# A change to a kernel

A Trainium2 kernel in Tile for eight cores. Each change is traced through the code before it is run; then its result is given, and at the end why.

## The inputs

From the reference program:

~~~python
kernel_name = 'mk_adaln_d1_jaxref_r8_cb290e'
_drawn_inputs = setup_float32
def setup_float32(seed: int=0):
    np.random.seed(seed)
    _w = jnp.asarray
    def _L0_attn_setup():
        import jax, jax.numpy as jnp
        import numpy as np
        B, T, DM = (1, 1024, 128)
        DS, DC, EXP = (16, 4, 2)
        DI = DM * EXP
        key = jax.random.key(0)
        ks = jax.random.split(key, 6)
        sc = lambda k, shape, s: jax.random.normal(k, shape, jnp.float32) * s
        return {'x': jax.random.normal(ks[0], (B, T, DM), jnp.float32), 'W_in': sc(ks[1], (DM, 2 * DI), 0.02), 'conv_w': sc(ks[2], (DI, 1, DC), 0.2), 'conv_b': jnp.zeros((DI,), jnp.float32), 'W_x': sc(ks[3], (DI, 2 * DS + 1), 0.02), 'A_log': jnp.log(jnp.arange(1, DS + 1, dtype=jnp.float32)), 'D': jnp.ones((DI,), jnp.float32), 'W_out': sc(ks[4], (DI, DM), 0.02)}
    _L0_attn_in = _L0_attn_setup()
    def _L0_ffn_setup():
        import jax, jax.numpy as jnp
        import numpy as np
        B, S, D = (4, 256, 128)
        E = 8
        TOPK = 2
        I = 938
        def _swiglu(x, gate_up, down):
            h = jnp.einsum('bsd,fd->bsf', x, gate_up)
            g, u = jnp.split(h, 2, axis=-1)
            return jnp.einsum('bsi,di->bsd', jax.nn.silu(g) * u, down)
        key = jax.random.key(0)
        ks = jax.random.split(key, 6)
        scale = 1.0 / np.sqrt(D)
        return {'hidden_states': jax.random.normal(ks[0], (B, S, D), dtype=jnp.float32), 'gate_weight': jax.random.normal(ks[1], (E, D), dtype=jnp.float32) * scale, 'shared_gate_up': jax.random.normal(ks[2], (2 * I, D), dtype=jnp.float32) * scale, 'shared_down': jax.random.normal(ks[3], (D, I), dtype=jnp.float32) * (1.0 / np.sqrt(I)), 'experts_gate_up': jax.random.normal(ks[4], (E, 2 * I, D), dtype=jnp.float32) * scale, 'experts_down': jax.random.normal(ks[5], (E, D, I), dtype=jnp.float32) * (1.0 / np.sqrt(I))}
    _L0_ffn_in = _L0_ffn_setup()
    _L0_c = _w((lambda *s: np.random.randn(*s).astype(np.float32) * 0.05)(16, 128))
    _L0_wmod = _w((lambda *s: np.random.randn(*s).astype(np.float32) * 0.05)(128, 6 * 128) * 128 ** (-0.5))
    _d = {'L0_attn_x': _L0_attn_in['x'], 'L0_attn_W_in': _L0_attn_in['W_in'], 'L0_attn_conv_w': _L0_attn_in['conv_w'], 'L0_attn_conv_b': _L0_attn_in['conv_b'], 'L0_attn_W_x': _L0_attn_in['W_x'], 'L0_attn_A_log': _L0_attn_in['A_log'], 'L0_attn_D': _L0_attn_in['D'], 'L0_attn_W_out': _L0_attn_in['W_out'], 'L0_ffn_gate_weight': _L0_ffn_in['gate_weight'], 'L0_ffn_shared_gate_up': _L0_ffn_in['shared_gate_up'], 'L0_ffn_shared_down': _L0_ffn_in['shared_down'], 'L0_ffn_experts_gate_up': _L0_ffn_in['experts_gate_up'], 'L0_ffn_experts_down': _L0_ffn_in['experts_down'], 'L0_c': _L0_c, 'L0_wmod': _L0_wmod}
    _x0 = _d['L0_attn_x']
    _d['L0_attn_x'] = jax.random.normal(jax.random.fold_in(jax.random.key(0), 1), (16, 256, 128), dtype=_x0.dtype)
    del _x0
    return _d
def setup_float32(seed=0):
    import zlib
    import numpy as np
    out = dict(_drawn_inputs(seed))
    spreads = {'L0_attn_conv_b': (0.0, 0.1), 'L0_attn_D': (1.0, 0.2)}
    factors = {}
    for name, (base, spread) in spreads.items():
        noise = np.random.default_rng([zlib.crc32(name.encode()), seed]).standard_normal(out[name].shape)
        drawn = base * np.exp(spread * noise) if base else spread * noise
        out[name] = jnp.asarray(drawn.astype(out[name].dtype))
    for name, factor in factors.items():
        out[name] = (out[name] * factor).astype(out[name].dtype)
    return out
def setup_inputs():
    return {k: jnp.asarray(v).astype(jnp.bfloat16) for k, v in setup_float32(0).items()}
~~~

## The kernel

This version passes the check below. Parts that the changes do not touch are left out, as marked.

~~~python
import ml_dtypes
import numpy as np
import concourse.bass as bass
from concourse import mybir
BF = mybir.dt.bfloat16
F32 = mybir.dt.float32
I32 = mybir.dt.int32
ALU = mybir.AluOpType
AF = mybir.ActivationFunctionType
GROUPS = [list(range(8))]
I = 938
NT = 4
EPS = 1e-5
CAP = 96
def input_shard_spec():
    r = ("core_a", "core_b", "hbm")
    return {"L0_attn_x": (r, None, None), "L0_c": (r, None)}
def _consts():
    r = np.arange(128)[:, None]
    t = np.arange(128)[None, :]
    t2 = np.arange(256)[None, :]
    p = np.arange(128)[None, :]
# ... lines 23 to 43 left out
    off, cols, at = {}, [], 0
# ... lines 45 to 50 left out
def kernel(tc, ins, outs):
# ... lines 52 to 56 left out
    CT = cn.shape[1]
    PE, DVE, ACT, POOL, SP = nc.tensor, nc.vector, nc.scalar, nc.gpsimd, nc.sync
    with tc.sbuf_pool(name="w", bufs=1) as wp, tc.sbuf_pool(name="t", bufs=2) as tp, tc.psum_pool(name="ps", bufs=1) as pp:
        def ps(shape, dt, name, tag="b", bufs=6):
            return pp.tile(shape, dt, name=name, tag=tag, bufs=bufs)
        MAN = {mybir.EngineType.PE, mybir.EngineType.DVE, mybir.EngineType.Activation, mybir.EngineType.Pool}
        x_sb = wp.tile([128, 2, 2, 128], BF, name="x_sb")
        cst = wp.tile([128, CT], BF, name="cst")
        crow = wp.tile([2, 128], BF, name="crow")
        rows = wp.tile([13, 128], BF, name="rows")
        sgr = wp.tile([4, 128], BF, name="sgr")
        tails = wp.tile([128, 9, 128], BF, name="tails")
        w_in = wp.tile([128, 512], BF, name="w_in")
        cw = wp.tile([128, 256, 4], BF, name="cw")
        wmod = wp.tile([128, 768], BF, name="wmod")
        w_x = wp.tile([128, 2, 33], BF, name="w_x")
        w_out = wp.tile([128, 2, 128], BF, name="w_out")
# ... lines 74 to 90 left out
        def K(name):
            a, b = off[name]
            return cst[:, a:b]
        guT = wp.tile([128, 8 * 2 * I], BF, name="guT")
        sguT = wp.tile([128, 2 * I], BF, name="sguT")
        dnT = wp.tile([128, 8, 1024], BF, name="dnT")
        sdnT = wp.tile([128, 8, 128], BF, name="sdnT")
# ... lines 98 to 113 left out
        with tc.manual_schedule(engines=MAN):
            zero = wp.tile([128, 512], BF, name="zero")
            DVE.memset(zero[:], 0.0)
            epst = wp.tile([128, 1], F32, name="epst")
            DVE.memset(epst[:], EPS)
            hT = wp.tile([128, 2, 259], BF, name="hT")
            POOL.memset(hT[:, :, 0:3], 0.0)
            halfneg = wp.tile([128, 2], F32, name="halfneg")
            POOL.memset(halfneg[:], -0.5)
            POOL.memset(tails[:, :, 0:86], 0.0)
            pw = pp.tile([128, 512], F32, name="pw", tag="pw", bufs=1)
            def warm(n, cols=512):
                for _ in range(n):
                    PE.matmul(out=pw[:, 0:cols], lhsT=zero[:, 0:128], rhs=zero[:, 0:cols], start=True, stop=True)
            warm(7)
            pr = ps([128, 2], BF, "pr")
            PE.transpose(out=pr[:], in_=crow[:], identity=ident[0:2, 0:2])
            warm(2)
            mv1 = wp.tile([128, NT, 2], F32, name="mv1")
            def stats(srcs, mv, i0):
                sts = []
                for t in srcs:
                    st = tp.tile([128, 6], F32, name="st", bufs=4)
                    DVE.bn_stats(out=st[:], in_=t)
                    sts.append(st)
                for j, st in enumerate(sts):
                    DVE.bn_aggr(out=mv[:, i0 + j, :], in_=st[:])
            rs1 = wp.tile([128, NT], F32, name="rs1")
            ex = wp.tile([128, 2], F32, name="ex")
            sc = wp.tile([128, 2], BF, name="sc")
            wk = wp.tile([128, 4, 256], BF, name="wk")
            xn = wp.tile([128, NT, 128], BF, name="xn")
            pt = [ps([128, 2, 128], BF, f"pt{s}") for s in range(2)]
            for k in range(3):
                POOL.tensor_tensor(out=wk[:, k, :], in0=w_in[:, 0:256], in1=cw[:, :, k], op=ALU.mult)
            zw = wp.tile([128, 256], BF, name="zw")
            POOL.tensor_scalar(out=zw[:], in0=w_in[:, 256:512], scalar1=0.5, scalar2=None, op0=ALU.mult)
            def rstd1(s):
                sl = slice(2 * s, 2 * s + 2)
                ACT.activation(out=rs1[:, sl], in_=mv1[:, sl, 1], func=AF.Ln, bias=epst[:])
                ACT.activation(out=rs1[:, sl], in_=rs1[:, sl], func=AF.Exp, scale=-0.5)
            def norm1(i):
                DVE.tensor_scalar(out=xn[:, i, :], in0=x_sb[:, i // 2, i % 2, :], scalar1=mv1[:, i, 0:1], scalar2=rs1[:, i:i + 1], op0=ALU.subtract, op1=ALU.mult)
                PE.transpose(out=pt[i // 2][:, i % 2, :], in_=xn[:, i, :], identity=ident)
            stats([x_sb[:, 0, i, :] for i in range(2)], mv1, 0)
            rstd1(0)
            stats([x_sb[:, 1, i, :] for i in range(2)], mv1, 2)
            rstd1(1)
            ACT.activation(out=ex[:], in_=pr[:], func=AF.Exp, scale=-1.0)
            ACT.preload_act_table_set("silu_and_others")
            norm1(0)
            norm1(1)
            DVE.tensor_scalar(out=ex[:], in0=ex[:], scalar1=1.0, scalar2=None, op0=ALU.add)
            DVE.reciprocal(out=ex[:], in_=ex[:])
            DVE.tensor_tensor(out=sc[:], in0=ex[:], in1=pr[:], op=ALU.mult)
            pm = ps([128, 4, 2], F32, "pm")
            for k, c0 in enumerate((0, 128, 384, 512)):
                PE.matmul(out=pm[:, k, :], lhsT=wmod[:, c0:c0 + 128], rhs=sc[:], start=True, stop=True)
            norm1(2)
            norm1(3)
            sa = wp.tile([128, 4, 2], F32, name="sa")
            DVE.tensor_copy(out=sa[:, 0::2, :], in_=pm[:, 0::2, :])
            DVE.tensor_scalar(out=sa[:, 1::2, :], in0=pm[:, 1::2, :], scalar1=1.0, scalar2=None, op0=ALU.add)
            gB = wp.tile([128, 2, 2, 128], F32, name="gB")
            wo = wp.tile([128, 2, 2, 128], BF, name="wo")
            graw = wp.tile([128, 2, 2, 128], F32, name="graw")
            sg = wp.tile([128, 2, 2, 128], F32, name="sg")
            pbs = []
            for s in range(2):
                pbs.append(ps([128, 512], F32, "pb"))
                PE.matmul(out=pbs[s][:], lhsT=sc[:, s:s + 1].broadcast_to([128, 128]), rhs=wmod[:, 256:768], start=True, stop=True)
            def gate_sign(eng, gi):
                gr, gs = graw[:, gi, :, :], sg[:, gi, :, :]
                eng.tensor_scalar(out=gs, in0=gr, scalar1=0.0, scalar2=2.0, op0=ALU.is_ge, op1=ALU.mult)
                eng.tensor_scalar(out=gs, in0=gs, scalar1=-1.0, scalar2=None, op0=ALU.add)
                eng.tensor_tensor(out=gr, in0=gr, in1=gs, op=ALU.mult)
            def gate_floor(eng, gi):
                gr, gs = graw[:, gi, :, :], sg[:, gi, :, :]
                eng.tensor_scalar(out=gr, in0=gr, scalar1=0.25, scalar2=None, op0=ALU.max)
                eng.tensor_tensor(out=gB[:, gi, :, :], in0=gr, in1=gs, op=ALU.mult)
            DVE.tensor_scalar(out=hT[:, 0, 3:259].rearrange("d (p a) -> d p a", a=2), in0=pt[0][:].rearrange("d a p -> d p a"), scalar1=sa[:, 1, 0:1], scalar2=sa[:, 0, 0:1], op0=ALU.mult, op1=ALU.add)
            DVE.tensor_tensor(out=wk[:, 3, :], in0=w_in[:, 0:256], in1=cw[:, :, 3], op=ALU.mult)
            ACT.activation(out=hT[:, 1, 3:259].rearrange("d (p a) -> d p a", a=2), in_=pt[1][:].rearrange("d a p -> d p a"), func=AF.Identity, scale=sa[:, 1, 1:2], bias=sa[:, 0, 1:2])
            for gi, c0 in ((0, 0), (1, 384)):
                for s in range(2):
                    ACT.copy(out=graw[:, gi, s, :], in_=pbs[s][:, c0:c0 + 128])
            pr2 = ps([128, 13], BF, "pr2")
            PE.transpose(out=pr2[:], in_=rows[:], identity=ident[0:13, 0:13])
            nA = wp.tile([128, 1], F32, name="nA")
            colv = wp.tile([128, 13], F32, name="colv")
            gwT = wp.tile([128, 8], BF, name="gwT")
            DVE.tensor_copy(out=colv[:], in_=pr2[:, 0:13])
            DVE.tensor_copy(out=gwT[:], in_=pr2[:, 0:8])
            cvb, dvec = colv[:, 8:10], colv[:, 10:12]
            xsT = wp.tile([128, 2, 2, 256], BF, name="xsT")
            szT = [wp.tile([128, 2, 256], BF, name=f"szT{s}") for s in range(2)]
            wbc = wp.tile([128, 2, 2, 8, 16], BF, name="wbc")
            for b in range(2):
                for h in range(2):
                    DVE.tensor_copy(out=wbc[:, h, b, :, :], in_=w_x[:, h, 1 + 16 * b:17 + 16 * b].unsqueeze(1).broadcast_to([128, 8, 16]))
            BCr = [wp.tile([128, 2, 256], BF, name=f"BCr{s}") for s in range(2)]
            pbcs = []
            def conv(s):
                for h in range(2):
                    pc = ps([128, 256], F32, "pc")
                    for k in range(4):
                        PE.matmul(out=pc[:], lhsT=wk[:, k, h * 128:(h + 1) * 128], rhs=hT[:, s, k:k + 256], start=(k == 0), stop=(k == 3))
                    ACT.activation(out=xsT[:, s, h, :], in_=pc[:], func=AF.Silu, bias=cvb[:, h:h + 1])
            def delta(s):
                for a in range(2):
                    i = 2 * s + a
                    for h in range(2):
                        PE.matmul(out=pd[:, i:i + 1], lhsT=xsT[:, s, h, a * 128:(a + 1) * 128], rhs=w_x[:, h, 0:1], start=(h == 0), stop=(h == 1))
            def bc(s):
                pbc = ps([128, 2, 256], F32, f"pbc{s}")
                for b in range(2):
                    for h in range(2):
                        PE.matmul(out=pbc[:, b, :], lhsT=wbc[:, h, b, :, :].rearrange("p a b -> p (a b)"), rhs=xsT[:, s, h, :], start=(h == 0), stop=(h == 1))
                pbcs.append(pbc)
            conv(0)
            conv(1)
            pd = ps([128, NT], F32, "pd")
            bc(0)
            delta(0)
            delta(1)
            bc(1)
            ACT.preload_act_table_set("natural_log_exp_and_others")
            dgD = wp.tile([128, 2, 128], BF, name="dgD")
            for h in range(2):
                DVE.tensor_scalar(out=dgD[:, h, :], in0=ident, scalar1=dvec[:, h:h + 1], scalar2=None, op0=ALU.mult)
            gate_sign(DVE, 0)
            gate_floor(DVE, 0)
            gate_sign(POOL, 1)
            dmin = wp.tile([128, NT], F32, name="dmin")
            DVE.tensor_scalar(out=dmin[:], in0=pd[:], scalar1=30.0, scalar2=None, op0=ALU.min)
            ACT.activation(out=dmin[:], in_=dmin[:], func=AF.Exp)
            ACT.activation(out=dmin[:], in_=dmin[:], func=AF.Ln, bias=1.0)
            ACT.activation(out=nA[:], in_=colv[:, 12:13], func=AF.Exp)
            DVE.tensor_scalar(out=nA[:], in0=nA[:], scalar1=-1.0, scalar2=None, op0=ALU.mult)
            ACT.preload_act_table_set("exp_and_others")
            BC = {(l, s): wp.tile([128, 2, 256], BF, name=f"BC{l}{s}") for l in range(3) for s in range(2)}
            DVE.tensor_copy(out=BCr[0][:], in_=pbcs[0][:])
            pxt = ps([128, NT, 256], BF, "pxt", "a1", 1)
            for i in range(NT):
                for h in range(2):
                    PE.transpose(out=pxt[:, i, h * 128:(h + 1) * 128], in_=xsT[:, i // 2, h, (i % 2) * 128:(i % 2) * 128 + 128], identity=ident)
            warm(2)
            def masked(eng, s, l, b, key):
                eng.tensor_tensor(out=BC[l, s][:, b, :], in0=BCr[s][:, b, :], in1=K(key), op=ALU.mult)
            dl = wp.tile([128, NT], F32, name="dl")
            dlb = wp.tile([128, NT], BF, name="dlb")
            DVE.tensor_tensor(out=dl[:], in0=dmin[:], in1=pd[:], op=ALU.max)
            DVE.tensor_copy(out=dlb[:], in_=dl[:])
            masked(POOL, 0, 2, 1, "c3")
            masked(POOL, 0, 1, 0, "b2")
            LL = wp.tile([128, NT, 256], BF, name="LL")
            l2a = off["l2"][0]
            xsd = wp.tile([128, NT, 256], BF, name="xsd")
            for i in range(2):
                DVE.tensor_scalar(out=LL[:, i, :], in0=cst[:, l2a:l2a + 256], scalar1=dl[:, i:i + 1], scalar2=None, op0=ALU.mult)
            for i in range(2, 4):
                POOL.tensor_tensor(out=LL[:, i, :], in0=cst[:, l2a:l2a + 256], in1=dlb[:, i:i + 1].broadcast_to([128, 256]), op=ALU.mult)
            def gate_w(s):
                POOL.tensor_tensor(out=wo[:, s, :, :], in0=w_out[:], in1=gB[:, 0, s, :].unsqueeze(1).broadcast_to([128, 2, 128]), op=ALU.mult)
            def dB(i):
                return dlb[:, i:i + 1].broadcast_to([128, 128])
            l1 = K("l1")
            pR = ps([128, 2], F32, "pR")
# ... lines 282 to 284 left out
            R1 = wp.tile([128, 2], F32, name="R1")
            DVE.tensor_copy(out=R1[:], in_=pR[:])
            v = {(l, s): wp.tile([128, 256], F32, name=f"v{l}{s}") for l in range(3) for s in range(2)}
            E = {(l, s): wp.tile([128, 256], BF, name=f"E{l}{s}") for l in range(3) for s in range(2)}
            BCS = {(l, s): wp.tile([128, 2, 256], BF, name=f"BCS{l}{s}") for l in range(3) for s in range(2)}
            pv, p12, p3, py, po = {}, {}, {}, {}, {}
            MT = [wp.tile([128, 384], BF, name=f"MT{s}") for s in range(2)]
            t3 = [wp.tile([128, 2, 128], F32, name=f"t3{s}") for s in range(2)]
            yT = [wp.tile([128, 2, 256], BF, name=f"yT{s}") for s in range(2)]
            tz = wp.tile([128, 512], F32, name="tz")
            def cums(s, l):
                if l == 0:
                    pv[0, s] = ps([128, 256], F32, "pv1")
                    PE.matmul(out=pv[0, s][:], lhsT=dB(2 * s), rhs=K("u"), start=True, stop=False)
                    PE.matmul(out=pv[0, s][:, 128:256], lhsT=dB(2 * s + 1), rhs=K("u")[:, 0:128], start=False, stop=True)
                    return
                pv[l, s] = ps([128, 2, 128], F32, f"pv{l + 1}")
                for a in range(2):
                    i = 2 * s + a
                    PE.matmul(out=pv[l, s][:, a, :], lhsT=dB(i), rhs=K(f"m{l + 1}a"), start=True, stop=False)
                    PE.matmul(out=pv[l, s][:, a, :], lhsT=LL[:, i, (l - 1) * 128:l * 128], rhs=K(f"m{l + 1}b"), start=False, stop=True)
            def v0(s):
                DVE.scalar_tensor_tensor(out=v[0, s][:], in0=pv[0, s][:], scalar=R1[:, s:s + 1], in1=K("s1"), op0=ALU.subtract, op1=ALU.mult)
            def absv(l, s):
                ACT.activation(out=v[l, s][:], in_=pv[l, s][:].rearrange("p i b -> p (i b)"), func=AF.Abs)
            def expo(l, s):
                ACT.activation(out=E[l, s][:], in_=v[l, s][:], func=AF.Exp, scale=nA[:])
            def scaled(l, s):
                if l < 2:
                    DVE.tensor_tensor(out=BCS[l, s][:], in0=E[l, s][:].unsqueeze(1).broadcast_to([128, 2, 256]), in1=BC[l, s][:], op=ALU.mult)
                else:
                    DVE.tensor_tensor(out=BCS[2, s][:, 1, :], in0=E[2, s][:], in1=BC[2, s][:, 1, :], op=ALU.mult)
                    DVE.tensor_tensor(out=BCS[2, s][:, 0, :], in0=E[2, s][:], in1=BCr[s][:, 0, :], op=ALU.mult)
            def xscale(i):
                DVE.tensor_scalar(out=xsd[:, i, :], in0=pxt[:, i, :], scalar1=dl[:, i:i + 1], scalar2=None, op0=ALU.mult)
            def bs(l, s, a, b):
                return BCS[l, s][:, 0, a:b]
            def cs(l, s, a, b):
                return BCS[l, s][:, 1, a:b]
            def scores1(s):
                p12[s] = ps([128, 384], F32, f"p12{s}")
                PE.matmul(out=p12[s][:, 0:256], lhsT=bs(0, s, 0, 128), rhs=cs(0, s, 0, 256), start=True, stop=False, skip_group_check=True)
                PE.matmul(out=p12[s][:, 256:384], lhsT=bs(0, s, 128, 256), rhs=cs(0, s, 128, 256), start=False, stop=False, skip_group_check=True)
            def scores3(s):
                p3[s] = ps([128, 2, 128], F32, f"p3{s}")
                for a in range(2):
                    PE.matmul(out=p3[s][:, a, :], lhsT=bs(2, s, a * 128, a * 128 + 128), rhs=cs(2, s, a * 128, a * 128 + 128), start=True, stop=True)
            def zmat(s):
                pz = ps([128, 2, 256], F32, "pz")
                for h in range(2):
                    PE.matmul(out=pz[:, h, :], lhsT=zw[:, h * 128:h * 128 + 128], rhs=hT[:, s, 3:259], start=True, stop=True)
                return pz
            def diag3(s):
                DVE.tensor_tensor(out=t3[s][:], in0=p3[s][:], in1=K("e3").unsqueeze(1).broadcast_to([128, 2, 128]), op=ALU.mult)
            def diag_all(s):
                DVE.tensor_tensor(out=MT[s][:].rearrange("p (a b) -> p a b", b=128)[:, 0::2, :], in0=p12[s][:].rearrange("p (a b) -> p a b", b=128)[:, 0::2, :], in1=t3[s][:], op=ALU.add)
            def level2(s):
                for a in range(2):
                    for b in range(4):
                        c0 = a * 128 + b * 32
                        o0 = 256 * a + b * 32
                        PE.matmul(out=p12[s][b * 32:b * 32 + 32, o0:o0 + 32], lhsT=bs(1, s, c0, c0 + 32), rhs=cs(1, s, c0, c0 + 32), start=False, stop=True, skip_group_check=True, tile_position=(0, 32 * b))
            def skip_term(s):
                py[s] = ps([128, 2, 256], F32, f"py{s}")
                for h in range(2):
                    PE.matmul(out=py[s][:, h, :], lhsT=dgD[:, h, :], rhs=xsT[:, s, h, :], start=True, stop=False, skip_group_check=True)
            def mix(s):
                for h in range(2):
                    hs = slice(h * 128, h * 128 + 128)
                    PE.matmul(out=py[s][:, h, :], lhsT=xsd[:, 2 * s, hs], rhs=MT[s][:, 0:256], start=False, stop=False, skip_group_check=True)
                    PE.matmul(out=py[s][:, h, 128:256], lhsT=xsd[:, 2 * s + 1, hs], rhs=MT[s][:, 256:384], start=False, stop=True, skip_group_check=True)
            def mt_copy(s):
                DVE.tensor_copy(out=MT[s][:, 128:256], in_=p12[s][:, 128:256])
            gate_w(0)
            gate_w(1)
            pix = wp.tile([128, 1], F32, name="pix")
            POOL.tensor_copy(out=pix[:], in_=K("pidx"))
            cums(0, 0)
            cums(0, 2)
            cums(0, 1)
            pz0 = zmat(0)
            v0(0)
            absv(2, 0)
            expo(0, 0)
            masked(DVE, 0, 0, 0, "b1")
            masked(DVE, 0, 0, 1, "c1")
            xscale(0)
            expo(2, 0)
            scaled(0, 0)
            absv(1, 0)
            expo(1, 0)
            scaled(2, 0)
            masked(DVE, 0, 1, 1, "c2")
            ACT.activation(out=tz[:], in_=pz0[:].rearrange("p a b -> p (a b)"), func=AF.Tanh)
            warm(2)
            scores1(0)
            scores3(0)
            skip_term(0)
            ACT.copy(out=BCr[1][:], in_=pbcs[1][:])
            mt_copy(0)
            scaled(1, 0)
            level2(0)
            cums(1, 2)
            cums(1, 1)
            cums(1, 0)
            diag3(0)
            xscale(1)
            diag_all(0)
            for l in (2, 1):
                absv(l, 1)
                expo(l, 1)
            masked(POOL, 1, 2, 1, "c3")
            masked(POOL, 1, 0, 0, "b1")
            masked(POOL, 1, 0, 1, "c1")
            masked(POOL, 1, 1, 0, "b2")
            masked(POOL, 1, 1, 1, "c2")
            DVE.scalar_tensor_tensor(out=szT[0][:].rearrange("p a b -> p (a b)"), in0=tz[:], scalar=1.0, in1=pz0[:].rearrange("p a b -> p (a b)"), op0=ALU.add, op1=ALU.mult)
            mix(0)
            x1 = wp.tile([128, NT, 128], F32, name="x1")
            mv2 = wp.tile([128, NT, 2], F32, name="mv2")
            rs2 = wp.tile([128, NT], F32, name="rs2")
            ve = wp.tile([128, NT], F32, name="ve")
            h2 = wp.tile([128, NT, 128], BF, name="h2")
            h2T = wp.tile([128, 512], BF, name="h2T")
            def gate_mul(s):
                DVE.tensor_tensor(out=yT[s][:], in0=py[s][:], in1=szT[s][:], op=ALU.mult)
            def gate_mm(s):
                po[s] = ps([128, 2, 128], F32, f"po{s}")
                for a in range(2):
                    for h in range(2):
                        PE.matmul(out=po[s][:, a, :], lhsT=yT[s][:, h, a::2], rhs=wo[:, s, h, :], start=(h == 0), stop=(h == 1))
            def resid(s):
                DVE.tensor_tensor(out=x1[:, 2 * s:2 * s + 2, :], in0=po[s][:], in1=x_sb[:, s, :, :], op=ALU.add)
                sts = []
                for a in range(2):
                    st = tp.tile([128, 6], F32, name="st", bufs=4)
                    DVE.bn_stats(out=st[:], in_=x1[:, 2 * s + a, :])
                    sts.append(st)
                return sts
            def rstd2(s, sts):
                sl = slice(2 * s, 2 * s + 2)
                for a in range(2):
                    DVE.bn_aggr(out=mv2[:, 2 * s + a, :], in_=sts[a][:])
                DVE.tensor_scalar(out=ve[:, sl], in0=mv2[:, sl, 1], scalar1=EPS, scalar2=None, op0=ALU.add)
                POOL.tensor_tensor(out=rs2[:, sl], in0=ve[:, sl], in1=halfneg[:], op=ALU.pow)
            def norm2(s):
                for a in range(2):
                    i = 2 * s + a
                    DVE.tensor_scalar(out=h2[:, i, :], in0=x1[:, i, :], scalar1=mv2[:, i, 0:1], scalar2=rs2[:, i:i + 1], op0=ALU.subtract, op1=ALU.mult)
            def norm2T_split(s):
                for a in range(2):
                    i = 2 * s + a
                    ph = ps([128, 128], BF, "ph")
                    PE.transpose(out=ph[:], in_=h2[:, i, :], identity=ident)
                    dst = h2T[:, i * 128:i * 128 + 128]
                    if a == 0:
                        ACT.activation(out=dst, in_=ph[:], func=AF.Identity, scale=sa[:, 3, s:s + 1], bias=sa[:, 2, s:s + 1])
                    else:
                        DVE.tensor_scalar(out=dst, in0=ph[:], scalar1=sa[:, 3, s:s + 1], scalar2=sa[:, 2, s:s + 1], op0=ALU.mult, op1=ALU.add)
            def norm2T(s):
                ph = ps([128, 2, 128], BF, "ph")
                for a in range(2):
                    PE.transpose(out=ph[:, a, :], in_=h2[:, 2 * s + a, :], identity=ident)
                ACT.activation(out=h2T[:, s * 256:s * 256 + 256], in_=ph[:].rearrange("p a b -> p (a b)"), func=AF.Identity, scale=sa[:, 3, s:s + 1], bias=sa[:, 2, s:s + 1])
            gate_mul(0)
            ptl = ps([128, 8, 128], BF, "ptl")
# ... lines 451 to 454 left out
            PE.transpose(out=pts[:, 128:132], in_=sgr[:], identity=ident[0:4, 0:4])
            ACT.copy(out=dnT[:, 7, :], in_=ptl[:].rearrange("p e d -> p (e d)"))
            gate_mm(0)
            v0(1)
            expo(0, 1)
            for i in (2, 3):
                ACT.mul(out=xsd[:, i, :], in_=pxt[:, i, :], mul=dl[:, i:i + 1])
            ACT.preload_act_table_set("silu_and_others")
            st0 = resid(0)
            rstd2(0, st0)
            scaled(2, 1)
            iota6 = wp.tile([128, CAP, 6], BF, name="iota6")
            POOL.tensor_copy(out=iota6[:], in_=K("iota").unsqueeze(2).broadcast_to([128, CAP, 6]))
            gate_floor(POOL, 1)
            scaled(0, 1)
            warm(6)
            scores3(1)
            warm(1, 384)
            scores1(1)
            warm(1, 384)
            norm2(0)
            norm2T_split(0)
            mt_copy(1)
            hs_ = wp.tile([128, 8, 512], BF, name="hs_")
            def shared_up(s, c, fused=True):
                c0 = c * 128 if c < 7 else 810
                t0 = s * 256
                pgu = ps([128, 2, 256], F32, "pgu")
                for k in range(2):
                    PE.matmul(out=pgu[:, k, :], lhsT=sguT[:, k * I + c0:k * I + c0 + 128], rhs=h2T[:, t0:t0 + 256], start=True, stop=True)
                sl = tp.tile([128, 256], BF, name="sl", bufs=4)
                ACT.activation(out=sl[:], in_=pgu[:, 0, :], func=AF.Silu)
                if fused:
                    DVE.tensor_tensor(out=hs_[:, c, t0:t0 + 256], in0=pgu[:, 1, :], in1=sl[:], op=ALU.mult)
                    return
                su = tp.tile([128, 256], BF, name="su", bufs=4)
                ACT.copy(out=su[:], in_=pgu[:, 1, :])
                POOL.tensor_tensor(out=hs_[:, c, t0:t0 + 256], in0=su[:], in1=sl[:], op=ALU.mult)
            def shared_down(i):
                for c in range(8):
                    PE.matmul(out=accs[i // 2][:, i % 2, :], lhsT=hs_[:, c, i * 128:(i + 1) * 128], rhs=sdnT[:, c, :], start=(c == 0 and i % 2 == 0), stop=False, skip_group_check=True)
            m8 = wp.tile([128, NT, 8], F32, name="m8")
            sel = wp.tile([128, NT, 8], BF, name="sel")
            ee = wp.tile([128, NT, 8], F32, name="ee")
            kc = [wp.tile([128, 2, 2, 8], BF, name=f"kc{s}") for s in range(2)]
            k1f = wp.tile([128, NT, 8], F32, name="k1f")
            P = wp.tile([128, NT, CAP, 6], BF, name="P")
            P01 = wp.tile([128, NT, 2, CAP], BF, name="P01")
            XT = [wp.tile([128, 8, CAP], BF, name=f"XT{s}") for s in range(2)]
            pls = []
            def logits(s):
                pls.append(ps([128, 2, 8], F32, "pl"))
                for a in range(2):
                    i = 2 * s + a
                    PE.matmul(out=pls[s][:, a, :], lhsT=h2T[:, i * 128:(i + 1) * 128], rhs=gwT[:], start=True, stop=True)
            def select(s):
                tl = slice(2 * s, 2 * s + 2)
                for a in range(2):
                    DVE.max(out=m8[:, 2 * s + a, :], in_=pls[s][:, a, :])
                DVE.tensor_tensor(out=sel[:, tl, :], in0=pls[s][:], in1=m8[:, tl, 1:2].broadcast_to([128, 2, 8]), op=ALU.is_ge)
                DVE.tensor_tensor(out=ee[:, tl, :], in0=pls[s][:], in1=m8[:, tl, 0:1].broadcast_to([128, 2, 8]), op=ALU.subtract)
            def rank(s):
                tl = slice(2 * s, 2 * s + 2)
                prk = ps([128, 2, 8], F32, "prk")
                PE.matmul(out=prk[:].rearrange("p a b -> p (a b)"), lhsT=K("us"), rhs=sel[:, tl, :].rearrange("p a b -> p (a b)"), start=True, stop=False, skip_group_check=True)
                PE.matmul(out=prk[:, 1, :], lhsT=K("u")[:, 128:256], rhs=sel[:, 2 * s, :], start=False, stop=True, skip_group_check=True)
                DVE.scalar_tensor_tensor(out=k1f[:, tl, :], in0=prk[:], scalar=1.0, in1=sel[:, tl, :], op0=ALU.add, op1=ALU.mult)
            def slots(s):
                tl = slice(2 * s, 2 * s + 2)
                DVE.tensor_copy(out=kc[s][:, 0, :, :], in_=k1f[:, tl, :])
            def onehot01(s, e):
                for a in range(2):
                    i = 2 * s + a
                    DVE.tensor_scalar(out=P01[:, i, e, :], in0=K("iota"), scalar1=k1f[:, i, e:e + 1], scalar2=None, op0=ALU.is_equal)
            def onehot(s):
                for a in range(2):
                    i = 2 * s + a
                    DVE.tensor_tensor(out=P[:, i, :, :], in0=iota6[:], in1=kc[s][:, 0, a, 2:8].unsqueeze(1).broadcast_to([128, CAP, 6]), op=ALU.is_equal)
            def gather01(s, e):
                px = ps([128, CAP], F32, "px")
                for a in range(2):
                    PE.matmul(out=px[:], lhsT=h2[:, 2 * s + a, :], rhs=P01[:, 2 * s + a, e, :], start=(a == 0), stop=(a == 1))
                ACT.activation(out=XT[s][:, e, :], in_=px[:], func=AF.Identity, scale=sa[:, 3, s:s + 1], bias=sa[:, 2, s:s + 1])
            def gather(s, j0, j1, eng):
                px = ps([128, (j1 - j0) * 6], F32, "px")
                for a in range(2):
                    PE.matmul(out=px[:], lhsT=h2[:, 2 * s + a, :], rhs=P[:, 2 * s + a, j0:j1, :].rearrange("p j e -> p (j e)"), start=(a == 0), stop=(a == 1))
                dst = XT[s][:, 2:8, j0:j1].rearrange("d e j -> d j e")
                srcv = px[:].rearrange("d (j e) -> d j e", e=6)
                if eng is ACT:
                    ACT.activation(out=dst, in_=srcv, func=AF.Identity, scale=sa[:, 3, s:s + 1], bias=sa[:, 2, s:s + 1])
                else:
                    DVE.tensor_scalar(out=dst, in0=srcv, scalar1=sa[:, 3, s:s + 1], scalar2=sa[:, 2, s:s + 1], op0=ALU.mult, op1=ALU.add)
            rows_d = [nc.dram_tensor(f"kc_rows{s}", [32, 128], BF) for s in range(2)]
            kcB = [wp.tile([CAP, 2, 2, 8, 128], BF, name=f"kcB{s}") for s in range(2)]
            def rows_out(s):
                pk = ps([32, 128], BF, "pk")
                PE.transpose(out=pk[:], in_=kc[s][:].rearrange("p k a b -> p (k a b)"), identity=ident)
                kT = wp.tile([32, 128], BF, name=f"kT{s}")
                ACT.copy(out=kT[:], in_=pk[:])
                SP.dma_start(out=rows_d[s][:], in_=kT[:])
            def rows_in(s):
                SP.dma_start(out=kcB[s][:].rearrange("p k i e t -> p (k i e t)"), in_=rows_d[s][:].rearrange("(o r) t -> o (r t)", o=1).broadcast_to([CAP, 4096]))
            om = wp.tile([128, 1], BF, name="om")
            omf = wp.tile([1, 1], F32, name="omf")
            flag = wp.tile([1, 1], I32, name="flag")
            en = wp.tile([128, NT, 8], F32, name="en")
            cwt = wp.tile([128, NT, 8], F32, name="cwt")
            zs = wp.tile([128, 2, NT], F32, name="zs")
# ... lines 564 to 578 left out
            def small(n=1):
                for _ in range(n):
                    if chain:
                        chain.pop(0)()
            hhs, PTs, ys = {}, {}, {}
            def up(n, k0, k1):
                s, e = n // 8, n % 8
                if k0 == 0:
                    hhs[n] = tp.tile([128, 8, CAP], BF, name="hh", bufs=3)
                w = k1 - k0
                pg = ps([128, 4, CAP], F32, "pg")
                pu = ps([128, 4, CAP], F32, "pu")
                for t, b in ((pg, 0), (pu, I)):
                    for c in range(k0, k1):
                        c0 = e * 2 * I + b + (c * 128 if c < 7 else 810)
                        PE.matmul(out=t[:, c - k0, :], lhsT=guT[:, c0:c0 + 128], rhs=XT[s][:, e, :], start=True, stop=True)
                sl = tp.tile([128, 4, CAP], BF, name="sle", bufs=3)
                ACT.activation(out=sl[:, 0:w, :], in_=pg[:, 0:w, :], func=AF.Silu)
                DVE.tensor_tensor(out=hhs[n][:, k0:k1, :], in0=pu[:, 0:w, :], in1=sl[:, 0:w, :], op=ALU.mult)
                small(1)
            def down(n):
                s, e = n // 8, n % 8
                small(1)
                py2 = ps([CAP, 128], F32, "py2")
                ys[n] = tp.tile([CAP, 128], BF, name="ye", bufs=12)
                for c in range(8):
                    PE.matmul(out=py2[:], lhsT=hhs[n][:, c, :], rhs=dnT[:, c, e * 128:e * 128 + 128], start=(c == 0), stop=(c == 7))
                ACT.copy(out=ys[n][:], in_=py2[:])
            def onehot_T(n):
                s, e = n // 8, n % 8
                PTs[n] = tp.tile([CAP, 2, 128], BF, name="PT", bufs=12)
                DVE.tensor_scalar(out=PTs[n][:], in0=kcB[s][:, 0, :, e, :], scalar1=pix[0:CAP, :], scalar2=None, op0=ALU.is_equal)
                POOL.tensor_tensor(out=PTs[n][:], in0=PTs[n][:], in1=kcB[s][:, 1, :, e, :], op=ALU.mult)
            def combine(n):
                s, e = n // 8, n % 8
                for a in range(2):
                    PE.matmul(out=accs[s][:, a, :], lhsT=PTs[n][:, a, :], rhs=ys[n][:], start=False, stop=(e == 7), skip_group_check=True)
            fin = [wp.tile([128, 256], BF, name=f"fin{s}") for s in range(2)]
            gate_t = wp.tile([128, 2, 128], F32, name="gate_t")
            def final(s):
                sl2 = slice(2 * s, 2 * s + 2)
                dst = fin[s][:].rearrange("p (a d) -> p a d", a=2)
                DVE.tensor_tensor(out=gate_t[:], in0=accs[s][:], in1=gB[:, 1, s, :].unsqueeze(1).broadcast_to([128, 2, 128]), op=ALU.mult)
                DVE.tensor_tensor(out=dst, in0=gate_t[:], in1=x1[:, sl2, :], op=ALU.add)
            allf = [wp.tile([128, 8, 256], BF, name=f"allf{s}") for s in range(2)]
            def send(cc, s):
                cc.remote_dma_broadcast_einops(allf[s][:], fin[s][:], remote_sem=cc.sems[s], repeat="R p f -> S p R f")
                cc.wait_inc(cc.sems[s], 16, acquire=[allf[s][:]])
                SP.dma_start(out=out_d[s::2].rearrange("r (p a) d -> p r (a d)", a=2), in_=allf[s][:])
            FILL = {1: [(0, 3, False)], 2: [(0, 4, False)], 3: [(0, 5, False)], 4: [(0, 6, False), (0, 7)], 5: [(1, 0, False)], 6: [(1, 1, False)], 7: [(1, 2, False)], 8: [(1, 3)], 9: [(1, 4)], 10: [(1, 5)], 11: [(1, 6)], 12: [(1, 7)]}
            SHARED_DOWN = {9: (0, 1), 13: (2, 3)}
            COMBINE = {9: (0, 1), 10: (2, 3, 4), 11: (5, 6, 7), 13: (8, 9), 14: (10, 11), 15: (12, 13)}
            DISPATCH = {7: (0, 1), 8: (2, 3, 4), 9: (5, 6, 7), 11: (8, 9), 12: (10, 11), 13: (12, 13), 14: (14, 15)}
            def step(n, mid=None):
                up(n, 0, 4)
                if mid:
                    mid()
                if n < 15:
                    up(n, 4, 8)
                else:
                    up(n, 4, 6)
                    down(14)
                    up(n, 6, 8)
                for a in FILL.get(n, ()):
                    shared_up(*a)
                    small(1)
                for i in SHARED_DOWN.get(n, ()):
                    shared_down(i)
                for m in COMBINE.get(n, ()):
                    combine(m)
                if 0 < n < 15:
                    down(n - 1)
                for m in DISPATCH.get(n, ()):
                    onehot_T(m)
                if n == 12:
                    final(0)
            H = CAP // 2
# ... lines 656 to 664 left out
            shared_up(0, 2, False)
            scaled(1, 1)
            level2(1)
            diag3(1)
# ... lines 669 to 673 left out
            pz1 = zmat(1)
            ACT.activation(out=szT[1][:], in_=pz1[:], func=AF.Silu, scale=2.0)
            skip_term(1)
            mix(1)
            gate_mul(1)
            def gather_rest(s):
                gather(s, 0, H, ACT)
                gather(s, H, CAP, (DVE, ACT)[s])
            step(1, lambda: gather_rest(0))
            gate_mm(1)
            ACT.copy(out=sguT[:, 1872:1876], in_=pts[:, 128:132])
# ... lines 685 to 707 left out
            def overflow():
                pom = ps([1, 128], BF, "pom")
                PE.transpose(out=pom[:], in_=om[:], identity=ident)
                DVE.tensor_reduce(out=omf[:], in_=pom[:], axis=mybir.AxisListType.X, op=ALU.max)
                DVE.tensor_scalar(out=flag[:], in0=omf[:], scalar1=float(CAP), scalar2=None, op0=ALU.is_gt)
# ... lines 713 to 717 left out
            with tc.If(flag_v > 0):
                cwo = wp.tile([128, NT, 8], F32, name="cwo")
                for s in range(2):
                    DVE.scalar_tensor_tensor(out=cwo[:, 2 * s:2 * s + 2, :], in0=k1f[:, 2 * s:2 * s + 2, :], scalar=float(CAP), in1=kc[s][:, 1, :, :], op0=ALU.is_gt, op1=ALU.mult)
                hf = wp.tile([128, 8, 512], BF, name="hf")
                slf = wp.tile([128, 512], BF, name="slf")
                tmp = wp.tile([128, 128], F32, name="tmp")
# ... lines 725 to 739 left out
            accs = [pp.tile([128, 2, 128], F32, name=f"acc{s}", tag=("pw", "a1")[s], bufs=1) for s in range(2)]
# ... lines 741 to 754 left out
~~~

## The check

Each version is built for the chip and then run in the instruction-level simulator with its race detector on. The run must end, and the outputs must be finite and agree with the reference within bounds. A version can fail by a data race, a semaphore race, a deadlock, NaN or inf, wrong values, a read of memory that it has not written, or a refusal by the build. The simulator fills memory that was never written with NaN and refuses most reads of bytes that still belong to an earlier tile. Tile gives a tile its slot at its first write; tiles of one tag take their slots in the order in which the code first writes them, while other ready work may be reordered; a deadlock over slots is found when the kernel is built. The race detector takes semaphore waits and drains, with what follows from them, as order. Queue order serves between TensorE's matmuls and transposes, except in the row-tile case below; on another engine it does not order a compute instruction's write after an earlier compute instruction's read, whatever the distance. It also counts as data races, when nothing orders them, two engines on one PSUM bank and 32-partition quadrant, reads included; two matmuls from different row tiles of one tiling mode into one bank and quadrant; and two Pool instructions in which different Q7 cores both read or both write the same 16 partitions, the cores being counted from each operand's start partition. A wait on an engine's compute instruction covers its earlier compute instructions. Most reads of SBUF or PSUM bytes last written under another tensor's name are refused, padding included.

## Change 1, to the kernel above

~~~diff
--- before.py
+++ after.py
@@ -172,6 +172,7 @@
             norm1(2)
             norm1(3)
             sa = wp.tile([128, 4, 2], F32, name="sa")
+            DVE.tensor_tensor(out=wk[:, 3, :], in0=w_in[:, 0:256], in1=cw[:, :, 3], op=ALU.mult)
             DVE.tensor_copy(out=sa[:, 0::2, :], in_=pm[:, 0::2, :])
             DVE.tensor_scalar(out=sa[:, 1::2, :], in0=pm[:, 1::2, :], scalar1=1.0, scalar2=None, op0=ALU.add)
             gB = wp.tile([128, 2, 2, 128], F32, name="gB")
@@ -180,23 +181,23 @@
             sg = wp.tile([128, 2, 2, 128], F32, name="sg")
             pbs = []
             for s in range(2):
-                pbs.append(ps([128, 512], F32, "pb"))
+                pbs.append(ps([128, 512], F32, "pb", *((("a1", 1), ("pw", 1))[s])))
                 PE.matmul(out=pbs[s][:], lhsT=sc[:, s:s + 1].broadcast_to([128, 128]), rhs=wmod[:, 256:768], start=True, stop=True)
-            def gate_sign(eng, gi):
+            def gate_clamp(eng, gi):
                 gr, gs = graw[:, gi, :, :], sg[:, gi, :, :]
-                eng.tensor_scalar(out=gs, in0=gr, scalar1=0.0, scalar2=2.0, op0=ALU.is_ge, op1=ALU.mult)
-                eng.tensor_scalar(out=gs, in0=gs, scalar1=-1.0, scalar2=None, op0=ALU.add)
-                eng.tensor_tensor(out=gr, in0=gr, in1=gs, op=ALU.mult)
-            def gate_floor(eng, gi):
-                gr, gs = graw[:, gi, :, :], sg[:, gi, :, :]
-                eng.tensor_scalar(out=gr, in0=gr, scalar1=0.25, scalar2=None, op0=ALU.max)
-                eng.tensor_tensor(out=gB[:, gi, :, :], in0=gr, in1=gs, op=ALU.mult)
+                return [
+                    lambda: eng.tensor_scalar(out=gs, in0=gr, scalar1=0.0, scalar2=2.0, op0=ALU.is_ge, op1=ALU.mult),
+                    lambda: eng.tensor_scalar(out=gs, in0=gs, scalar1=-1.0, scalar2=None, op0=ALU.add),
+                    lambda: eng.tensor_tensor(out=gr, in0=gr, in1=gs, op=ALU.mult),
+                    lambda: eng.tensor_scalar(out=gr, in0=gr, scalar1=0.25, scalar2=None, op0=ALU.max),
+                    lambda: eng.tensor_tensor(out=gB[:, gi, :, :], in0=gr, in1=gs, op=ALU.mult),
+                ]
             DVE.tensor_scalar(out=hT[:, 0, 3:259].rearrange("d (p a) -> d p a", a=2), in0=pt[0][:].rearrange("d a p -> d p a"), scalar1=sa[:, 1, 0:1], scalar2=sa[:, 0, 0:1], op0=ALU.mult, op1=ALU.add)
-            DVE.tensor_tensor(out=wk[:, 3, :], in0=w_in[:, 0:256], in1=cw[:, :, 3], op=ALU.mult)
             ACT.activation(out=hT[:, 1, 3:259].rearrange("d (p a) -> d p a", a=2), in_=pt[1][:].rearrange("d a p -> d p a"), func=AF.Identity, scale=sa[:, 1, 1:2], bias=sa[:, 0, 1:2])
-            for gi, c0 in ((0, 0), (1, 384)):
+            def gate_copy(gi):
                 for s in range(2):
-                    ACT.copy(out=graw[:, gi, s, :], in_=pbs[s][:, c0:c0 + 128])
+                    ACT.copy(out=graw[:, gi, s, :], in_=pbs[s][:, 384 * gi:384 * gi + 128])
+            gate_copy(0)
             pr2 = ps([128, 13], BF, "pr2")
             PE.transpose(out=pr2[:], in_=rows[:], identity=ident[0:13, 0:13])
             nA = wp.tile([128, 1], F32, name="nA")
@@ -241,18 +242,18 @@
             dgD = wp.tile([128, 2, 128], BF, name="dgD")
             for h in range(2):
                 DVE.tensor_scalar(out=dgD[:, h, :], in0=ident, scalar1=dvec[:, h:h + 1], scalar2=None, op0=ALU.mult)
-            gate_sign(DVE, 0)
-            gate_floor(DVE, 0)
-            gate_sign(POOL, 1)
+            for op in gate_clamp(DVE, 0):
+                op()
+            gate_ops = gate_clamp(POOL, 1)
             dmin = wp.tile([128, NT], F32, name="dmin")
             DVE.tensor_scalar(out=dmin[:], in0=pd[:], scalar1=30.0, scalar2=None, op0=ALU.min)
+            DVE.tensor_copy(out=BCr[0][:], in_=pbcs[0][:])
             ACT.activation(out=dmin[:], in_=dmin[:], func=AF.Exp)
             ACT.activation(out=dmin[:], in_=dmin[:], func=AF.Ln, bias=1.0)
             ACT.activation(out=nA[:], in_=colv[:, 12:13], func=AF.Exp)
-            DVE.tensor_scalar(out=nA[:], in0=nA[:], scalar1=-1.0, scalar2=None, op0=ALU.mult)
+            gate_copy(1)
             ACT.preload_act_table_set("exp_and_others")
             BC = {(l, s): wp.tile([128, 2, 256], BF, name=f"BC{l}{s}") for l in range(3) for s in range(2)}
-            DVE.tensor_copy(out=BCr[0][:], in_=pbcs[0][:])
             pxt = ps([128, NT, 256], BF, "pxt", "a1", 1)
             for i in range(NT):
                 for h in range(2):
@@ -262,10 +263,13 @@
                 eng.tensor_tensor(out=BC[l, s][:, b, :], in0=BCr[s][:, b, :], in1=K(key), op=ALU.mult)
             dl = wp.tile([128, NT], F32, name="dl")
             dlb = wp.tile([128, NT], BF, name="dlb")
+            masked(DVE, 0, 0, 0, "b1")
+            masked(DVE, 0, 0, 1, "c1")
+            masked(POOL, 0, 2, 1, "c3")
+            masked(POOL, 0, 1, 0, "b2")
+            masked(POOL, 0, 1, 1, "c2")
             DVE.tensor_tensor(out=dl[:], in0=dmin[:], in1=pd[:], op=ALU.max)
             DVE.tensor_copy(out=dlb[:], in_=dl[:])
-            masked(POOL, 0, 2, 1, "c3")
-            masked(POOL, 0, 1, 0, "b2")
             LL = wp.tile([128, NT, 256], BF, name="LL")
             l2a = off["l2"][0]
             xsd = wp.tile([128, NT, 256], BF, name="xsd")
@@ -363,32 +367,30 @@
             cums(0, 2)
             cums(0, 1)
             pz0 = zmat(0)
+            DVE.tensor_scalar(out=nA[:], in0=nA[:], scalar1=-1.0, scalar2=None, op0=ALU.mult)
             v0(0)
             absv(2, 0)
+            DVE.tensor_scalar(out=v[1, 0][:], in0=pv[1, 0][:].rearrange("p i b -> p (i b)"), scalar1=0.0, scalar2=None, op0=ALU.abs_max)
             expo(0, 0)
-            masked(DVE, 0, 0, 0, "b1")
-            masked(DVE, 0, 0, 1, "c1")
-            xscale(0)
             expo(2, 0)
+            expo(1, 0)
+            ACT.activation(out=tz[:], in_=pz0[:].rearrange("p a b -> p (a b)"), func=AF.Tanh)
             scaled(0, 0)
-            absv(1, 0)
-            expo(1, 0)
             scaled(2, 0)
-            masked(DVE, 0, 1, 1, "c2")
-            ACT.activation(out=tz[:], in_=pz0[:].rearrange("p a b -> p (a b)"), func=AF.Tanh)
             warm(2)
             scores1(0)
             scores3(0)
             skip_term(0)
+            for i in range(2):
+                ACT.mul(out=xsd[:, i, :], in_=pxt[:, i, :], mul=dl[:, i:i + 1])
             ACT.copy(out=BCr[1][:], in_=pbcs[1][:])
+            scaled(1, 0)
             mt_copy(0)
-            scaled(1, 0)
             level2(0)
             cums(1, 2)
             cums(1, 1)
             cums(1, 0)
             diag3(0)
-            xscale(1)
             diag_all(0)
             for l in (2, 1):
                 absv(l, 1)
@@ -465,7 +467,6 @@
             scaled(2, 1)
             iota6 = wp.tile([128, CAP, 6], BF, name="iota6")
             POOL.tensor_copy(out=iota6[:], in_=K("iota").unsqueeze(2).broadcast_to([128, CAP, 6]))
-            gate_floor(POOL, 1)
             scaled(0, 1)
             warm(6)
             scores3(1)
@@ -630,6 +631,8 @@
             COMBINE = {9: (0, 1), 10: (2, 3, 4), 11: (5, 6, 7), 13: (8, 9), 14: (10, 11), 15: (12, 13)}
             DISPATCH = {7: (0, 1), 8: (2, 3, 4), 9: (5, 6, 7), 11: (8, 9), 12: (10, 11), 13: (12, 13), 14: (14, 15)}
             def step(n, mid=None):
+                if gate_ops and n:
+                    gate_ops.pop(0)()
                 up(n, 0, 4)
                 if mid:
                     mid()
~~~

### Trace

1. The diff, hunk by hunk.
 - The `wk[:, 3, :]` product moves up on VectorE, ahead of the two `sa` instructions.
 - `pbs[0]` leaves tag "b" for tag "a1" with bufs 1, and `pbs[1]` leaves it for tag "pw" with bufs 1. Both are [128, 512] F32, 2048 bytes, one bank.
 - `gate_sign` and `gate_floor` become a list of five closures; `gate_copy(gi)` replaces the copy loop.
 - The gate 0 list runs at once on VectorE. The gate 1 list is kept in `gate_ops`, and `gate_copy(1)` moves down before `pxt`.
 - The `BCr[0]` copy moves up, the negation of `nA` moves down, and five `masked` calls are grouped, with "c2" now on Pool.
 - `v[1, 0]` comes from VectorE with `abs_max`; `xsd` 0 and 1 come from ScalarE; the order of `scaled(1, 0)` and `mt_copy(0)` swaps.
 - `gate_floor(POOL, 1)` goes, and `step` pops one gate closure for n above 0.

2. The moved `wk` product. Its inputs `w_in` and `cw` are loaded weights, and its only reader is `conv`, at k = 3, later in the code. Slices 0 to 2 are written by Pool into other bytes. Closed.

3. `pbs[0]` in "a1". The tag has one slot. In the printed code its users are `pbs[0]`, `pxt` and `accs[1]`, in that order of first write. The write of `pxt` has to wait for the release of `pbs[0]`, whose last readers are the s = 0 copies of `gate_copy(1)`. Does that wait close a cycle? `gate_copy(1)` sits on ScalarE after the Exp and Ln of `dmin`, which need `pd`, and after the Exp of `nA`. `pd` is written by `delta(0)` and `delta(1)`, which stand on TensorE before the `pxt` transposes. ScalarE can therefore reach the copies without `pxt`, and the slot frees. `pxt` is 4 * 256 * 2 = 2048 bytes, so the sizes agree. No cycle through "a1".

4. `pbs[1]` in "pw". The slot's first holder is `pw = pp.tile([128, 512], F32, name="pw", tag="pw", bufs=1)`, first written by `warm(7)`. `warm` closes over that tile: `PE.matmul(out=pw[:, 0:cols], ...)`. Before the `pbs` loop it has written 7 times and then 2 times, so the one slot belongs to `pw` when `PE.matmul(out=pbs[1][:], ...)` asks for it.

5. When does `pw` give the slot up? A release depends on all accessors of the tile, not only on those traced so far. The accessors after the `pbs` loop are all printed: `warm(2)` after the `pxt` transposes, `warm(2)` before `scores1(0)`, `warm(6)` before `scores3(1)`, and `warm(1, 384)` twice after that. The change removes none of them and does not rebind `pw`. The release therefore stands after the last `warm(1, 384)` at the earliest.

6. Can those late warm matmuls run ahead of the `pbs[1]` matmul? Their data need only `zero`, so a free scheduler could hoist them. The section is opened by `with tc.manual_schedule(engines=MAN)`, however, and MAN contains `mybir.EngineType.PE`, so TensorE keeps the written order. The Trainium skill states of the hardware too that matmuls start and complete in program order; only weight loads are pulled ahead. By hand: the `pbs[0]` matmul issues into "a1"; the `pbs[1]` matmul needs the "pw" slot; that slot needs the last `warm(1, 384)`; and that matmul is behind `pbs[1]` on the same engine. The cycle has two members and no data value or timing opens it.

7. Does the old code have the same shape? There the only other printed user of "pw" is `accs[0]`, created near the end, after every printed `warm`. Its wait is on earlier instructions, so the one slot passed cleanly. The new second holder falls in the middle of the first holder's life, which is the difference.

8. Gate 1 ordering. `gate_ops` holds five closures. `step` pops one at each n from 1 to 5, on Pool, in the order is_ge, add, mult, max, mult. `graw[:, 1]` is written by `gate_copy(1)` long before. `gB[:, 1]` is complete at n = 5, and its first printed reader is `final(0)` at n = 12. `gB[:, 0]` is complete before `gate_w(0)`. The lambdas bind `gr` and `gs` per call, so no late binding mixes the gates.

9. `nA`. The Exp writes it on ScalarE. The negation stands before `v0(0)`, and the first reader of the scale is `expo(0, 0)` after it. Sign and order are right.

10. The `masked` group. `BCr[0]` is copied from `pbcs[0]` before all five. The keys b1, c1, c3, b2 and c2 fill the same `BC` slices as before. Pool reads and writes SBUF only, and each operand starts at partition 0, so the Q7 cores keep their own partitions.

11. `v[1, 0]` by `abs_max` with 0.0 gives the absolute value from one PSUM input, which VectorE may take, into an SBUF F32 tile. `expo(1, 0)` follows. For `xsd` 0 and 1, ScalarE reads `pxt` with `dl` as scale, before `mix(0)`; the same form serves 2 and 3. `absv(1, 0)` was its former writer, and no second writer remains.

12. `scaled(1, 0)` before `mt_copy(0)`: `level2(0)` needs both the scaled tile and, for the shared bank of `p12[0]`, the finished copy. Both stand before it in VectorE order, and Tile adds the waits.

13. Weighing. Steps 2, 3 and 8 to 12 close. The slot cycle of steps 4 to 6 holds on every schedule that keeps TensorE's written order, and it is met while slots are assigned, before any value is computed. The forecast is a deadlock over the single "pw" slot, reported at build time: `pbs[1]` waits for a release that its own successors on TensorE must bring about.

Verdict before the run: it deadlocks (chance of passing: 5 in 100).

### Result

The version deadlocked.

~~~text
concourse.bass_interp.DeadlockException: Deadlock detected!
Tile pb_233 (needed by I-234, InstMatmult from kernel.py::185) is waiting for a slot of tag 'pw' of pool 'ps' (bufs=1); all of that tag's slots are held by pw_164.
If the tiles on a line above must be live at the same time, raise bufs= for their tag or give some of them another tag.
Core 0, ins I-238, InstTensorCopy from kernel.py::199 deadlocked waiting for instruction I-234, InstMatmult from kernel.py::185 to complete in instruction I-238
Core 0, ins I-240, InstMatmult from kernel.py::202 deadlocked waiting for instruction I-234, InstMatmult from kernel.py::185 to start in instruction I-240
Core 0, ins I-244, InstTensorCopy from kernel.py::206 deadlocked waiting for instruction I-240, InstMatmult from kernel.py::202 to complete in instruction I-244
Core 0, ins I-245, InstTensorCopy from kernel.py::207 deadlocked waiting for instruction I-244, InstTensorCopy from kernel.py::206 to start in instruction I-245
Core 0, ins I-250, InstTensorCopy from kernel.py::214 deadlocked waiting for instruction I-245, InstTensorCopy from kernel.py::207 to start in instruction I-250
Core 0, ins I-251, InstTensorCopy from kernel.py::214 deadlocked waiting for instruction I-250, InstTensorCopy from kernel.py::214 to start in instruction I-251
Core 0, ins I-252, InstTensorCopy from kernel.py::214 deadlocked waiting for instruction I-251, InstTensorCopy from kernel.py::214 to start in instruction I-252
Core 0, ins I-257, InstMatmult from kernel.py::221 deadlocked waiting for instruction I-240, InstMatmult from kernel.py::202 to start in instruction I-257
Core 0, ins I-258, InstMatmult from kernel.py::221 deadlocked waiting for instruction I-240, InstMatmult from /op
~~~

## Trying a fix

Steps 4 to 6 found this fault: pb_233, needed by matmul I-234, is pbs[1], and pw_164 is the warm tile holding the only slot of tag 'pw'. This repair uses the bank without a second holder; writing into pw itself keeps both gate products outside tag "b".

~~~diff
--- before.py
+++ after.py
@@ -182,5 +182,5 @@
             pbs = []
             for s in range(2):
-                pbs.append(ps([128, 512], F32, "pb", *((("a1", 1), ("pw", 1))[s])))
+                pbs.append(pw if s else ps([128, 512], F32, "pb", "a1", 1))
                 PE.matmul(out=pbs[s][:], lhsT=sc[:, s:s + 1].broadcast_to([128, 128]), rhs=wmod[:, 256:768], start=True, stop=True)
             def gate_clamp(eng, gi):
~~~

The s = 1 product now needs no new slot: pw has the same shape and dtype. The next printed warm(2) stands after gate_copy(1) and the pxt transposes, so it overwrites pw only after ScalarE has read it; Tile adds that wait. ScalarE needs only pd and earlier work to get there, so no cycle closes. Tag "b" loses two holders. Remaining risk lies in left-out lines or the untested later parts of the change, such as abs_max. Chance of passing: 88 in 100.

The patched version stopped with an error in the simulator.

~~~text
concourse.bass_interp.WorkerFailure: Worker process crashed during simulation: 1 (exit code 1), 2 (exit code 1), 3 (exit code 1), 4 (exit code 1), 5 (exit code 1), 6 (exit code 1), 7 (exit code 1), 8 (exit code 1)
Worker 1 raised NotImplementedError: DVE TensorScalarPtr wait:S[PE_88]>=77 out=[dt.float32@v10_357_set:[[256, 128], [1, 256]]] in=[dt.float32@pv2_392_set:[[256, 128], [1, 256]], 0] op0=AluOpType.abs_max reverse0=False op1=AluOpType.bypass reverse1=False apply_transpose=False is_tensor_scalar_addr=False is_scalar_tensor_tensor=False is_tensor_tensor_scan=False negate_second_output=False  update:S[DVE_88]++1 layer=timed_kernel: abs_max has no VectorE implementation on trn2 (neuron-cc rejects it); use GpSimd
(The other workers' errors are in this exception's `raised`, and on stderr.)
~~~

### A second try, on top of the first

The first fault is gone: the build's complaint about tag 'pw' no longer appears, and the run now reaches the simulator. There another fault that it hid shows. Worker 1 names output v10_357_set, input pv2_392_set, op0 abs_max and op1 bypass, and says that abs_max has no VectorE implementation on trn2. That is the instruction that change 1 added after absv(2, 0) to write v[1, 0]. Step 11 checked its value and its PSUM input, but not whether the engine has the operation. The message suggests GpSimd, which cannot read PSUM. A repair has to form the absolute value on VectorE from operations it has: -x by mult, then the larger of x and -x. Each instruction then takes one PSUM input. No other printed line uses abs_max.

~~~diff
--- before.py
+++ after.py
@@ -371,5 +371,6 @@
             v0(0)
             absv(2, 0)
-            DVE.tensor_scalar(out=v[1, 0][:], in0=pv[1, 0][:].rearrange("p i b -> p (i b)"), scalar1=0.0, scalar2=None, op0=ALU.abs_max)
+            DVE.tensor_scalar(out=v[1, 0][:], in0=pv[1, 0][:].rearrange("p i b -> p (i b)"), scalar1=-1.0, scalar2=None, op0=ALU.mult)
+            DVE.tensor_tensor(out=v[1, 0][:], in0=pv[1, 0][:].rearrange("p i b -> p (i b)"), in1=v[1, 0][:], op=ALU.max)
             expo(0, 0)
             expo(2, 0)
~~~

The larger of x and -x is exactly the absolute value, and VectorE already runs mult in tensor_scalar and, for dl, max in tensor_tensor with a PSUM input. The second instruction reads and writes v[1, 0] over the same elements, and Tile orders it after the first. expo(1, 0) then waits for the second. No tile is added, so slots stay as they were. What remains is a fault later in the run that the stop hid, which seems unlikely. Chance of passing: 88 in 100.

The patched version passed the check.

The run confirms that both patches together pass, in the simulator and not on a chip; the patch cures both faults. `pbs[1]` stays outside tag "b" and `v[1, 0]` stays on VectorE, now in two instructions instead of one. The `warm(2)` after the `pxt` transposes must now wait until `gate_copy(1)` has read `pw`. The second try's "has to" is too strong: `absv(1, 0)` on ScalarE, as before the change, forms the same value. The moved `masked` calls and gate closures passed with the rest, not tested alone.

## Why change 1 failed

By Tile's rule a tile keeps its slot until its last accessor, and `manual_schedule(engines=MAN)` keeps TensorE in written order, so TensorE cannot make the first write of a second tile in a one-slot tag between two of its own uses of the holder. Before the change `pbs` stood in tag "b" and the next printed user of "pw" was `accs[0]`.

The second rule comes from the second message: VectorE on trn2 has no `abs_max`. Before the change `absv(1, 0)` formed the value on ScalarE with `AF.Abs`.

On a chip. The build stops while the instructions are being ordered, so no program exists and nothing reaches a chip.

The trace in hindsight. The forecast was right, and by the real cause; steps 4 to 6 decided it. Step 5's "all printed" cannot be checked, as lines are left out, but the printed `warm` calls alone close the cycle. The result settles that the late `warm` matmuls were not hoisted, the doubt in step 6.

Step 11 does not hold, and step 13 should not have counted it as closed: it took `abs_max` on VectorE as available, and the run after the first try refused it. The first fault had hidden this one. The patched version keeps the gate closures, the moved `nA` negation and the `masked` group, but not the `abs_max` operation.

To carry over. When a tile is moved to a tag with one slot, list every later use of the tile that already holds that slot, helper functions that close over it included; if one follows the new tile's first write on an engine that `manual_schedule` keeps in written order, or depends on that write through other engines, the slot never frees. When work is moved to another engine, check too that this engine has the operation.
